# A change to a kernel

A Trainium2 kernel in Tile for eight cores. Each change is traced through the code before it is run; then its result is given, and at the end why.

## The inputs

From the reference program:

~~~python
kernel_name = 'mk_sandwich_d1_jaxref_r4_e464f4'
def setup_float32(seed: int=0):
    np.random.seed(seed)
    _w = jnp.asarray
    def _L0_attn_setup():
        import jax, jax.numpy as jnp
        import numpy as np
        EPS = 1e-06
        N_HEADS = 16
        def _stable_softmax(x):
            x_max = jax.lax.stop_gradient(jnp.max(x, axis=-1, keepdims=True))
            exp_x = jnp.exp(jnp.clip(x - x_max, -50.0, 50.0))
            return exp_x / (jnp.sum(exp_x, axis=-1, keepdims=True) + EPS)
        key = jax.random.key(0)
        k1, k2, k3 = jax.random.split(key, 3)
        B, S, D = (2, 512, 256)
        x = jax.random.normal(k1, (B, S, D), dtype=jnp.float32)
        Wqkv = jax.random.normal(k2, (3 * D, D), dtype=jnp.float32) * 0.02
        Wout = jax.random.normal(k3, (D, D), dtype=jnp.float32) * (0.02 / np.sqrt(2))
        return {'x': x, 'Wqkv': Wqkv, 'Wout': Wout}
    _L0_attn_in = _L0_attn_setup()
    def _L0_ffn_setup():
        import jax, jax.numpy as jnp
        import numpy as np
        D_IN, D_HID = (256, 1024)
        def _ternary(key, shape):
            return jax.random.randint(key, shape, -1, 2).astype(jnp.float32)
        def _tlin(x, w, s):
            return jnp.einsum('bsi,oi->bso', x, w) * s
        key = jax.random.key(0)
        ks = jax.random.split(key, 12)
        inv = lambda fan: 1.0 / np.sqrt(fan).astype(np.float32)
        return {'x': jax.random.normal(ks[0], (4, 512, D_IN), dtype=jnp.float32), 'w1_w': _ternary(ks[1], (D_HID, D_IN)), 'w1_s': jax.random.uniform(ks[2], (D_HID,), dtype=jnp.float32) * inv(D_IN), 'w2_w': _ternary(ks[3], (D_HID, D_IN)), 'w2_s': jax.random.uniform(ks[4], (D_HID,), dtype=jnp.float32) * inv(D_IN), 'h1_w': _ternary(ks[5], (D_HID, D_HID)), 'h1_s': jax.random.uniform(ks[6], (D_HID,), dtype=jnp.float32) * inv(D_HID), 'h2_w': _ternary(ks[7], (D_HID, D_HID)), 'h2_s': jax.random.uniform(ks[8], (D_HID,), dtype=jnp.float32) * inv(D_HID), 'w3_w': _ternary(ks[9], (D_IN, D_HID)), 'w3_s': jax.random.uniform(ks[10], (D_IN,), dtype=jnp.float32) * inv(D_HID)}
    _L0_ffn_in = _L0_ffn_setup()
    _d = {'L0_attn_x': _L0_attn_in['x'], 'L0_attn_Wqkv': _L0_attn_in['Wqkv'], 'L0_attn_Wout': _L0_attn_in['Wout'], 'L0_ffn_w1_w': _L0_ffn_in['w1_w'], 'L0_ffn_w1_s': _L0_ffn_in['w1_s'], 'L0_ffn_w2_w': _L0_ffn_in['w2_w'], 'L0_ffn_w2_s': _L0_ffn_in['w2_s'], 'L0_ffn_h1_w': _L0_ffn_in['h1_w'], 'L0_ffn_h1_s': _L0_ffn_in['h1_s'], 'L0_ffn_h2_w': _L0_ffn_in['h2_w'], 'L0_ffn_h2_s': _L0_ffn_in['h2_s'], 'L0_ffn_w3_w': _L0_ffn_in['w3_w'], 'L0_ffn_w3_s': _L0_ffn_in['w3_s']}
    _x0 = _d['L0_attn_x']
    _d['L0_attn_x'] = jax.random.normal(jax.random.fold_in(jax.random.key(0), 1), (4, 1024, 256), dtype=_x0.dtype)
    del _x0
    return _d
def setup_inputs():
    return {k: jnp.asarray(v).astype(jnp.bfloat16) for k, v in setup_float32(0).items()}
~~~

## The kernel

This version passes the check below.

~~~python
import contextlib
import concourse.bass as bass
import concourse.tile as tile
from concourse import mybir
BF = mybir.dt.bfloat16
F32 = mybir.dt.float32
ALU = mybir.AluOpType
ACT = mybir.ActivationFunctionType
PSUM = bass.MemoryType.PSUM
ET = mybir.EngineType
def input_shard_spec():
    return {"L0_attn_x": (("core_a", "core_b"), None, None)}
def kernel(tc, ins, outs):
    with contextlib.ExitStack() as es:
        Kernel(tc, ins, outs[0], es).run()
SB = (3, 2)
MC = 4
class Kernel:
    def __init__(self, tc, ins, out, es):
        self.tc, self.nc, self.ins, self.out = tc, tc.nc, ins, out
        pool = lambda **k: es.enter_context(tc.tile_pool(**k))
        self.cp = pool(name="const", bufs=1)
        self.wk = pool(name="work", bufs=2)
        self.pp = pool(name="pt", bufs=3)
        self.ps_s = pool(name="ps_s", bufs=1, space=PSUM)
        self.ps_av = pool(name="ps_av", bufs=1, space=PSUM)
        self.ps_m = pool(name="ps_m", bufs=2, space=PSUM)
    def run(self):
        engines = {ET.PE, ET.Activation, ET.DVE, ET.Pool}
        with self.tc.manual_schedule(engines=engines):
            self.loads()
            self.consts()
            self.main()
            self.gather()
    def loads(self):
        nc, cp, ins = self.nc, self.cp, self.ins
        x = ins["L0_attn_x"][0, :, :]
        self.xs = xs = cp.tile([128, 8, 256], BF, name="xs")
        xv = x.rearrange("(h i p) d -> p i h d", h=2, p=128)
        for i0, n in ((0, 1), (1, 3)):
            for i in range(i0, i0 + n):
                nc.scalar.dma_start(out=xs[:, 2 * i:2 * i + 2, :], in_=xv[:, i, :, :])
        def wT(name, rows, cols):
            t = cp.tile([128, cols // 128, rows], BF, name=name + "T")
            nc.sync.dma_start_transpose(out=t[:], in_=ins[name][:, :])
            return t
        self.wqkvT = wT("L0_attn_Wqkv", 768, 256)
        self.sb = {}
        for n, w in (("w1", 1024), ("w2", 1024), ("h1", 1024), ("h2", 1024), ("w3", 256)):
            t = cp.tile([128, w], BF, name="sb_" + n)
            nc.sync.dma_start(out=t[:], in_=ins[f"L0_ffn_{n}_s"][:].unsqueeze(0).to_broadcast([128, w]))
            self.sb[n] = t
        self.woT = wT("L0_attn_Wout", 256, 256)
        self.raw = {}
        for n, r, c in (("w1", 1024, 256), ("w2", 1024, 256), ("h1", 1024, 1024), ("h2", 1024, 1024), ("w3", 256, 1024)):
            self.raw[n] = wT(f"L0_ffn_{n}_w", r, c)
        self.xo = cp.tile([128, 4, 256], BF, name="xo")
        off = nc.sync.snap(nc.sync.partition_id() % 2 * 512)
        nc.sync.dma_start(out=self.xo[:], in_=x[bass.ds(off, 512), :].rearrange("(t p) d -> p t d", p=128))
        self.half = nc.tensor.snap(nc.tensor.partition_id() % 2)
    def consts(self):
        nc, cp = self.nc, self.cp
        warm = cp.tile([128, 1], F32, name="warm")
        self.ones = cp.tile([128, 512], BF, name="ones")
        nc.vector.memset(self.ones[:], 1.0)
        self.mhalf = cp.tile([128, 1], F32, name="mhalf")
        nc.gpsimd.memset(self.mhalf[:], -0.5)
        nc.scalar.activation(out=warm[:], in_=self.mhalf[:], func=ACT.Exp)
        self.ident = ident = cp.tile([128, 128], BF, name="ident")
        nc.gpsimd.memset(ident[:], 1.0)
        nc.gpsimd.affine_select(out=ident[:], in_=ident[:], compare_op=ALU.is_equal, fill=0.0, base=0, pattern=[[-1, 128]], channel_multiplier=1)
        msk = cp.tile([128, 4, 2], F32, name="msk")
        nc.gpsimd.memset(msk[:], 1.0)
        nc.gpsimd.affine_select(out=msk[:], in_=msk[:], compare_op=ALU.is_ge, fill=0.0, base=0, pattern=[[-32, 4], [-16, 2]], channel_multiplier=1)
        nc.gpsimd.affine_select(out=msk[:], in_=msk[:], compare_op=ALU.is_ge, fill=0.0, base=15, pattern=[[32, 4], [16, 2]], channel_multiplier=-1)
        self.m2 = m2 = cp.tile([128, 2], F32, name="m2")
        nc.gpsimd.tensor_tensor(out=msk[:, 0:2, :], in0=msk[:, 0:2, :], in1=msk[:, 2:4, :], op=ALU.add)
        nc.gpsimd.tensor_tensor(out=m2[:], in0=msk[:, 0, :], in1=msk[:, 1, :], op=ALU.add)
        self.KT = cp.tile([128, 2, 1024], BF, name="KT")
        self.Qm = cp.tile([128, 2, 4, 2, 128], BF, name="Qm")
        self.V = cp.tile([128, 8, 16, 17], BF, name="V")
        nc.gpsimd.memset(self.V[:, :, :, 16:17], 1.0)
        self.xT = cp.tile([128, 2, 1024], BF, name="xT")
    def rstd(self, var, tag):
        r = self.wk.tile([128, 1], F32, name="r" + tag)
        self.nc.vector.tensor_scalar(out=var, in0=var, scalar1=1e-5, scalar2=None, op0=ALU.add)
        self.nc.gpsimd.tensor_tensor(out=r[:], in0=var, in1=self.mhalf[:], op=ALU.pow)
        return r[:]
    def stats(self, src, tag):
        nc, wk = self.nc, self.wk
        st = wk.tile([128, 6], F32, name="st" + tag)
        mv = wk.tile([128, 2], F32, name="mv" + tag)
        nc.vector.bn_stats(out=st[:], in_=src)
        nc.vector.bn_aggr(out=mv[:], in_=st[:])
        return mv[:, 0:1], self.rstd(mv[:, 1:2], tag)
    def p_stats(self, p):
        nc, wk = self.nc, self.wk
        mv = wk.tile([128, 2, 2], F32, name="mv1")
        sts = [wk.tile([128, 6], F32, name=f"st1{h}") for h in range(2)]
        for h in range(2):
            nc.vector.bn_stats(out=sts[h][:], in_=self.xs[:, 2 * p + h, :])
        for h in range(2):
            nc.vector.bn_aggr(out=mv[:, h, :], in_=sts[h][:])
        r = wk.tile([128, 2], F32, name="r1")
        nc.vector.tensor_scalar(out=mv[:, :, 1], in0=mv[:, :, 1], scalar1=1e-5, scalar2=None, op0=ALU.add)
        nc.gpsimd.tensor_tensor(out=r[:], in0=mv[:, :, 1], in1=self.mhalf[:].to_broadcast([128, 2]), op=ALU.pow)
        self.st1[p] = mv, r
    def p_norm(self, p):
        nc = self.nc
        mv, r = self.st1.pop(p)
        xn = self.wk.tile([128, 2, 256], BF, name="xn")
        pT = self.ps_m.tile([128, 2, 2, 128], BF, name="pm")
        for h in range(2):
            nc.vector.tensor_scalar(out=xn[:, h, :], in0=self.xs[:, 2 * p + h, :], scalar1=mv[:, h, 0:1], scalar2=r[:, h:h + 1], op0=ALU.subtract, op1=ALU.mult)
            for d in range(2):
                nc.tensor.transpose(out=pT[:, h, d, :], in_=xn[:, h, d * 128:(d + 1) * 128], identity=self.ident[:])
        self.pT[p] = pT
    def xT_of(self, p, d):
        return self.xT[:, d, :].rearrange("p (h t) -> p h t", h=2)[:, :, p * 128:(p + 1) * 128]
    def p_xT(self, p):
        self.nc.vector.tensor_copy(out=self.xT[:].rearrange("p d (h t) -> p h d t", h=2)[:, :, :, p * 128:(p + 1) * 128], in_=self.pT.pop(p)[:])
    def p_k(self, p):
        nc, W = self.nc, self.wqkvT
        pk = self.ps_m.tile([128, 2, 2, 128], F32, name="pm")
        for g in range(2):
            for d in range(2):
                nc.tensor.matmul(pk[:, g, :, :], lhsT=W[:, d, 256 + g * 128:256 + (g + 1) * 128], rhs=self.xT_of(p, d), start=d == 0, stop=d == 1)
        o = self.KT[:, :, p * 256:(p + 1) * 256].rearrange("p g (h t) -> p g h t", h=2)
        if p == 0:
            nc.scalar.copy(out=o, in_=pk[:])
        else:
            nc.vector.tensor_copy(out=o, in_=pk[:])
    def p_q(self, b):
        nc, W = self.nc, self.wqkvT
        pq = self.ps_m.tile([128, 2, 128], F32, name="pm")
        for d in range(2):
            rhs = self.xT[:, d, bass.ds(self.half * 512 + b * 128, 128)]
            for g in range(2):
                nc.tensor.matmul(pq[:, g, :], lhsT=W[:, d, g * 128:(g + 1) * 128], rhs=rhs, start=d == 0 and g == 0, stop=d == 1, skip_group_check=True)
        nc.vector.tensor_tensor(out=self.Qm[:, :, b, :, :], in0=pq[:].unsqueeze(2).to_broadcast([128, 2, 2, 128]),
                                in1=self.m2[:].unsqueeze(1).unsqueeze(3).to_broadcast([128, 2, 2, 128]), op=ALU.mult)
    def p_v(self, p):
        nc = self.nc
        pv = self.ps_m.tile([128, 2, 16, 16], F32, name="pm")
        for h in range(2):
            for d in range(2):
                nc.tensor.matmul(pv[:, h, :, :], lhsT=self.xT[:, d, h * 512 + p * 128:h * 512 + (p + 1) * 128], rhs=self.wqkvT[:, d, 512:768], start=d == 0, stop=d == 1)
        nc.vector.tensor_copy(out=self.V[:, 2 * p:2 * p + 2, :, 0:16], in_=pv[:])
    def prescale(self):
        for n in ("w1", "w2", "h1", "h2", "w3"):
            t = self.raw[n]
            for k in range(t.shape[1]):
                self.nc.vector.tensor_tensor(out=t[:, k, :], in0=t[:, k, :], in1=self.sb[n][:], op=ALU.mult)
                yield
    def s_unit(self, u, warm=0):
        nc = self.nc
        cs = self.units[u]
        n = len(cs)
        s = self.ps_s.tile([128, SB[u % 2], 512], F32, name=f"s{u % 2}")
        for _ in range(warm):
            nc.tensor.matmul(s[:, 0, 0:256], lhsT=self.ident[:], rhs=self.ones[:, 0:256], start=True, stop=True)
        for g in range(2):
            for i, (b, kt, j) in enumerate(cs):
                nc.tensor.matmul(s[:, i, g * 256:(g + 1) * 256], lhsT=self.KT[32 * j:32 * j + 32, g, kt * 128:(kt + 1) * 128],
                                 rhs=self.Qm[32 * j:32 * j + 32, g, b, :, :], start=True, stop=True)
        return s
    def exp_unit(self, u, s):
        n = len(self.units[u])
        P = self.pp.tile([128, 3, 2, 2, 128], BF, name="P")
        self.nc.scalar.activation(out=P[:, 0:n].rearrange("p a b c d -> p (a b c d)"), in_=s[:, 0:n].rearrange("p a b -> p (a b)"), func=ACT.Exp, scale=0.25)
        return P
    def av_combo(self, P, i, b, kt, j):
        nc = self.nc
        if kt == 0 and j == 0:
            self.av = self.ps_av.tile([128, 512], F32, name="av")[:, 0:272].rearrange("p (h d) -> p h d", d=17)
        for g in range(2):
            for h in range(2):
                H = g * 8 + 2 * j + h
                nc.tensor.matmul(self.av[:, H, :], lhsT=P[:, i, g, h, :], rhs=self.V[:, kt, H, :], start=(kt == 0 and j == 0 and g == 0 and h == 0),
                                 stop=(kt == 7 and j == 3 and g == 1 and h == 1), skip_group_check=True)
    def post(self, b, av):
        nc, wk, ps = self.nc, self.wk, self.ps_m
        den = wk.tile([128, 16], F32, name="den")
        nc.vector.tensor_scalar(out=den[:], in0=av[:, :, 16], scalar1=1e-6, scalar2=None, op0=ALU.add)
        rden = wk.tile([128, 16], F32, name="rden")
        nc.vector.reciprocal(out=rden[:], in_=den[:])
        o = wk.tile([128, 16, 16], BF, name="o")
        nc.vector.tensor_tensor(out=o[:], in0=av[:, :, 0:16], in1=rden[:].unsqueeze(2).to_broadcast([128, 16, 16]), op=ALU.mult)
        yield
        pT = ps.tile([128, 2, 128], BF, name="pm")
        of = o[:].rearrange("p h d -> p (h d)")
        for d in range(2):
            nc.tensor.transpose(out=pT[:, d, :], in_=of[:, d * 128:(d + 1) * 128], identity=self.ident[:])
        oT = wk.tile([128, 2, 128], BF, name="oT")
        nc.vector.tensor_copy(out=oT[:], in_=pT[:])
        yield
        pa = ps.tile([128, 256], F32, name="pm")
        for d in range(2):
            nc.tensor.matmul(pa[:], lhsT=oT[:, d, :], rhs=self.woT[:, d, :], start=d == 0, stop=d == 1)
        mu, r = self.stats(pa[:], "2")
        t = wk.tile([128, 256], F32, name="t2")
        nc.vector.tensor_scalar(out=t[:], in0=pa[:], scalar1=mu, scalar2=r, op0=ALU.subtract, op1=ALU.mult)
        x1 = wk.tile([128, 256], F32, name="x1", bufs=3)
        nc.vector.tensor_tensor(out=x1[:], in0=t[:], in1=self.xo[:, b, :], op=ALU.add)
        mu, r = self.stats(x1[:], "3")
        xn = wk.tile([128, 256], BF, name="xn3")
        nc.vector.tensor_scalar(out=xn[:], in0=x1[:], scalar1=mu, scalar2=r, op0=ALU.subtract, op1=ALU.mult)
        yield
        yield
        pT = ps.tile([128, 2, 128], BF, name="pm")
        for d in range(2):
            nc.tensor.transpose(out=pT[:, d, :], in_=xn[:, d * 128:(d + 1) * 128], identity=self.ident[:])
        x1T = wk.tile([128, 2, 128], BF, name="x1T", bufs=3)
        nc.vector.tensor_copy(out=x1T[:], in_=pT[:])
        self.ready.append((b, x1, x1T))
    def ffn(self, b, x1, x1T):
        nc, wk, ps = self.nc, self.wk, self.ps_m
        R = self.raw
        last = b == 3
        hT = wk.tile([128, 8, 128], BF, name="hT")
        z = wk.tile([128, 8, 2, 128], F32, name="z")
        th = wk.tile([128, 8, 128], F32, name="th")
        def act1(m0, m1):
            nc.scalar.activation(out=th[:, m0:m1, :], in_=z[:, m0:m1, 0, :], func=ACT.Tanh, scale=0.5)
            nc.vector.scalar_tensor_tensor(out=th[:, m0:m1, :], in0=th[:, m0:m1, :], scalar=1.0, in1=z[:, m0:m1, 0, :], op0=ALU.add, op1=ALU.mult)
            nc.vector.scalar_tensor_tensor(out=hT[:, m0:m1, :], in0=th[:, m0:m1, :], scalar=0.5, in1=z[:, m0:m1, 1, :], op0=ALU.mult, op1=ALU.mult)
        for q in range(4):
            p1 = ps.tile([128, 2, 2, 128], F32, name="pm")
            for mi in range(2):
                m = q * 2 + mi
                for w, Wt in enumerate((R["w1"], R["w2"])):
                    for d in range(2):
                        nc.tensor.matmul(p1[:, mi, w, :], lhsT=Wt[:, d, m * 128:(m + 1) * 128], rhs=x1T[:, d, :], start=d == 0, stop=d == 1)
            nc.vector.tensor_copy(out=z[:, q * 2:q * 2 + 2, :, :], in_=p1[:])
            yield 530
            if last:
                act1(q * 2, q * 2 + 2)
        if not last:
            yield self.wait(1)
            act1(0, 8)
        if not last:
            yield self.wait(1)
        cur = hT
        for li, Wt in enumerate((R["h1"], R["h2"])):
            nxt = wk.tile([128, 8, 128], BF, name=f"g{li}")
            pre = None if last else wk.tile([128, 8, 128], F32, name=f"pre{li}")
            for m2 in range(8 // MC):
                p = ps.tile([128, MC, 128], F32, name="pm")
                for m in range(MC):
                    mm = m2 * MC + m
                    for k in range(8):
                        nc.tensor.matmul(p[:, m, :], lhsT=Wt[:, k, mm * 128:(mm + 1) * 128], rhs=cur[:, k, :], start=k == 0, stop=k == 7)
                    if m < MC - 1:
                        yield 530
                o = (nxt if last else pre)[:, m2 * MC:(m2 + 1) * MC, :]
                if last:
                    nc.scalar.activation(out=o, in_=p[:], func=ACT.Gelu)
                else:
                    nc.vector.tensor_copy(out=o, in_=p[:])
                yield 530
            if not last:
                self.pending.append((pre, nxt))
                self.windows += 1
                w = self.windows
                while self.wdone < w:
                    yield self.wait(1)
                yield self.wait(1)
            cur = nxt
        py = ps.tile([128, 256], F32, name="pm")
        for k in range(8):
            nc.tensor.matmul(py[:], lhsT=cur[:, k, :], rhs=R["w3"][:, k, :], start=k == 0, stop=k == 7)
        mu, r = self.stats(py[:], "4")
        t = wk.tile([128, 256], F32, name="t4")
        nc.vector.tensor_scalar(out=t[:], in0=py[:], scalar1=mu, scalar2=r, op0=ALU.subtract, op1=ALU.mult)
        nc.vector.tensor_tensor(out=self.fin[:, b, :], in0=t[:], in1=x1[:], op=ALU.add)
        yield 1060
    def wait(self, n):
        return ("wait", self.u + n)
    def window(self):
        for pre, nxt in self.pending:
            self.nc.scalar.activation(out=nxt[:].rearrange("p a b -> p (a b)"), in_=pre[:].rearrange("p a b -> p (a b)"), func=ACT.Gelu)
            self.wdone += 1
        self.pending = []
    def work(self, quota):
        used = 0
        while self.ready:
            self.workers.append([self.ffn(*self.ready.pop(0)), 0])
        while used < quota:
            run = [w for w in self.workers if w[1] <= self.u]
            if not run:
                return
            c = next(run[0][0], None)
            if c is None:
                self.workers.remove(run[0])
            elif isinstance(c, tuple):
                run[0][1] = c[1]
            else:
                used += c
    def main(self):
        self.fin = self.cp.tile([128, 4, 256], BF, name="fin")
        combos = [(b, kt, j) for b in range(4) for kt in range(8) for j in range(4)]
        self.units = []
        while combos:
            n = SB[len(self.units) % 2]
            self.units.append(combos[:n])
            combos = combos[n:]
        self.ready, self.workers, self.pending, posts = [], [], [], []
        self.windows = self.wdone = 0
        self.st1, nc = {}, self.nc
        scale = self.prescale()
        QUOTA, marks = 1000, [32 + 26, 64 + 26, 96 + 26]
        n = len(self.units)
        warm = self.ps_s.tile([128, SB[1], 512], F32, name="s1")
        for _ in range(12):
            nc.tensor.matmul(warm[:, 0, :], lhsT=self.ones[:, 0:128], rhs=self.ones[:], start=True, stop=True)
        def fill(k):
            for _ in range(k):
                nc.tensor.matmul(warm[:, 0, 0:256], lhsT=self.ones[:, 0:128], rhs=self.ones[:, 0:256], start=True, stop=True)
        self.pT = {}
        self.p_stats(0)
        self.p_norm(0)
        self.p_stats(1)
        fill(2)
        self.p_xT(0)
        self.p_k(0)
        self.p_q(0)
        self.p_norm(1)
        fill(3)
        s = {0: self.s_unit(0)}
        self.p_xT(1)
        st = [(2, self.p_k, 1), (5, self.p_v, 0), (6, self.p_stats, 2), (8, self.p_norm, 2), (8, self.p_xT, 2), (10, self.p_v, 1), (12, self.p_k, 2),
              (12, self.p_stats, 3), (15, self.p_norm, 3), (15, self.p_xT, 3), (16, self.p_v, 2), (20, self.p_k, 3), (23, self.p_v, 3),
              (26, self.p_q, 1), (28, self.p_q, 2), (30, self.p_q, 3)]
        pend, done = [], 0
        for u in range(n):
            self.u = u
            if u + 1 < n:
                s[u + 1] = self.s_unit(u + 1, warm=int(done < 36))
            P = self.exp_unit(u, s.pop(u))
            done = sum(len(c) for c in self.units[:u + 1])
            while st and st[0][0] <= done:
                _, fn, arg = st.pop(0)
                fn(arg)
            posts = [p for p in posts if next(p, 0) != 0]
            todo, pend = pend, [(P, i, *c) for i, c in enumerate(self.units[u])]
            for item in todo:
                self.av_combo(*item)
                if item[3] == 7 and item[4] == 3:
                    posts.append(self.post(item[2], self.av))
                    next(posts[-1])
            if done >= 32:
                next(scale, None)
                next(scale, None)
            if marks and done >= marks[0]:
                marks.pop(0)
                self.window()
            self.work(QUOTA)
        for item in pend:
            self.av_combo(*item)
        posts.append(self.post(3, self.av))
        while posts or self.ready or self.workers:
            self.u += 1
            posts = [p for p in posts if next(p, 0) != 0]
            self.window()
            self.work(QUOTA)
    def gather(self):
        tc, nc = self.tc, self.nc
        fin = self.fin
        every = self.cp.tile([128, 8, 1024], BF, name="every")
        with tc.collective(replica_groups=[list(range(8))], shared_outs=[every[:]], sems=1) as cc:
            (recv,) = cc.sems
            inc = cc.remote_dma_broadcast_einops(every[:], fin[:].rearrange("p b d -> p (b d)"), remote_sem=recv, repeat="R p f -> S p R f")
            cc.wait_inc(recv, inc, acquire=[every[:]])
        o4 = self.out[:, :, :].flatten_outer_dims().rearrange("(r b p) d -> p r b d", p=128, b=4)
        for r in range(8):
            eng = nc.sync if r % 2 == 0 else nc.scalar
            eng.dma_start(out=o4[:, r, :, :], in_=every[:, r, :].rearrange("p (b d) -> p b d", d=256))
~~~

## The check

Each version is built for the chip and then run in the instruction-level simulator with its race detector on. The run must end, and the outputs must be finite and agree with the reference within bounds. A version can fail by a data race, a semaphore race, a deadlock, NaN or inf, wrong values, a read of memory that it has not written, or a refusal by the build. The simulator fills memory that was never written with NaN and refuses most reads of bytes that still belong to an earlier tile. Tile gives a tile its slot at its first write; tiles of one tag take their slots in the order in which the code first writes them, while other ready work may be reordered; a deadlock over slots is found when the kernel is built.

## Change 1, to the kernel above

~~~diff
--- before.py
+++ after.py
@@ -13,18 +13,16 @@
 def kernel(tc, ins, outs):
     with contextlib.ExitStack() as es:
         Kernel(tc, ins, outs[0], es).run()
-SB = (3, 2)
-MC = 4
 class Kernel:
     def __init__(self, tc, ins, out, es):
         self.tc, self.nc, self.ins, self.out = tc, tc.nc, ins, out
         pool = lambda **k: es.enter_context(tc.tile_pool(**k))
         self.cp = pool(name="const", bufs=1)
         self.wk = pool(name="work", bufs=2)
-        self.pp = pool(name="pt", bufs=3)
-        self.ps_s = pool(name="ps_s", bufs=1, space=PSUM)
+        self.pp = pool(name="pt", bufs=6)
+        self.ps_s = pool(name="ps_s", bufs=3, space=PSUM)
         self.ps_av = pool(name="ps_av", bufs=1, space=PSUM)
-        self.ps_m = pool(name="ps_m", bufs=2, space=PSUM)
+        self.ps_m = pool(name="ps_m", bufs=1, space=PSUM)
     def run(self):
         engines = {ET.PE, ET.Activation, ET.DVE, ET.Pool}
         with self.tc.manual_schedule(engines=engines):
@@ -121,23 +119,30 @@
         self.nc.vector.tensor_copy(out=self.xT[:].rearrange("p d (h t) -> p h d t", h=2)[:, :, :, p * 128:(p + 1) * 128], in_=self.pT.pop(p)[:])
     def p_k(self, p):
         nc, W = self.nc, self.wqkvT
-        pk = self.ps_m.tile([128, 2, 2, 128], F32, name="pm")
+        if p == 0:
+            self.kq = self.s_slot()
+            pk = self.kq[:, 0, :].rearrange("p (g h t) -> p g h t", g=2, h=2)
+        else:
+            pk = self.ps_m.tile([128, 2, 2, 128], F32, name="pm")[:]
         for g in range(2):
             for d in range(2):
                 nc.tensor.matmul(pk[:, g, :, :], lhsT=W[:, d, 256 + g * 128:256 + (g + 1) * 128], rhs=self.xT_of(p, d), start=d == 0, stop=d == 1)
         o = self.KT[:, :, p * 256:(p + 1) * 256].rearrange("p g (h t) -> p g h t", h=2)
         if p == 0:
-            nc.scalar.copy(out=o, in_=pk[:])
+            nc.scalar.copy(out=o, in_=pk)
         else:
-            nc.vector.tensor_copy(out=o, in_=pk[:])
+            nc.vector.tensor_copy(out=o, in_=pk)
     def p_q(self, b):
         nc, W = self.nc, self.wqkvT
-        pq = self.ps_m.tile([128, 2, 128], F32, name="pm")
+        if b == 0:
+            pq = self.kq[:, 1, 0:256].rearrange("p (g t) -> p g t", g=2)
+        else:
+            pq = self.ps_m.tile([128, 2, 128], F32, name="pm")[:]
         for d in range(2):
             rhs = self.xT[:, d, bass.ds(self.half * 512 + b * 128, 128)]
             for g in range(2):
                 nc.tensor.matmul(pq[:, g, :], lhsT=W[:, d, g * 128:(g + 1) * 128], rhs=rhs, start=d == 0 and g == 0, stop=d == 1, skip_group_check=True)
-        nc.vector.tensor_tensor(out=self.Qm[:, :, b, :, :], in0=pq[:].unsqueeze(2).to_broadcast([128, 2, 2, 128]),
+        nc.vector.tensor_tensor(out=self.Qm[:, :, b, :, :], in0=pq.unsqueeze(2).to_broadcast([128, 2, 2, 128]),
                                 in1=self.m2[:].unsqueeze(1).unsqueeze(3).to_broadcast([128, 2, 2, 128]), op=ALU.mult)
     def p_v(self, p):
         nc = self.nc
@@ -147,27 +152,29 @@
                 nc.tensor.matmul(pv[:, h, :, :], lhsT=self.xT[:, d, h * 512 + p * 128:h * 512 + (p + 1) * 128], rhs=self.wqkvT[:, d, 512:768], start=d == 0, stop=d == 1)
         nc.vector.tensor_copy(out=self.V[:, 2 * p:2 * p + 2, :, 0:16], in_=pv[:])
     def prescale(self):
-        for n in ("w1", "w2", "h1", "h2", "w3"):
+        for n in ("w1", "w2", "h1", "h2"):
             t = self.raw[n]
             for k in range(t.shape[1]):
                 self.nc.vector.tensor_tensor(out=t[:, k, :], in0=t[:, k, :], in1=self.sb[n][:], op=ALU.mult)
                 yield
-    def s_unit(self, u, warm=0):
+        t = self.raw["w3"]
+        self.nc.vector.tensor_tensor(out=t[:], in0=t[:], in1=self.sb["w3"][:].unsqueeze(1).to_broadcast([128, 8, 256]), op=ALU.mult)
+    def s_slot(self):
+        return self.ps_s.tile([128, 2, 512], F32, name="s")
+    def s_pair(self, t, warm=0):
         nc = self.nc
-        cs = self.units[u]
-        n = len(cs)
-        s = self.ps_s.tile([128, SB[u % 2], 512], F32, name=f"s{u % 2}")
+        b, kt = divmod(t, 8)
+        ss = [self.s_slot(), self.s_slot()]
         for _ in range(warm):
-            nc.tensor.matmul(s[:, 0, 0:256], lhsT=self.ident[:], rhs=self.ones[:, 0:256], start=True, stop=True)
+            nc.tensor.matmul(ss[0][:, 0, 0:256], lhsT=self.ident[:], rhs=self.ones[:, 0:256], start=True, stop=True)
         for g in range(2):
-            for i, (b, kt, j) in enumerate(cs):
-                nc.tensor.matmul(s[:, i, g * 256:(g + 1) * 256], lhsT=self.KT[32 * j:32 * j + 32, g, kt * 128:(kt + 1) * 128],
+            for j in range(4):
+                nc.tensor.matmul(ss[j // 2][:, j % 2, g * 256:(g + 1) * 256], lhsT=self.KT[32 * j:32 * j + 32, g, kt * 128:(kt + 1) * 128],
                                  rhs=self.Qm[32 * j:32 * j + 32, g, b, :, :], start=True, stop=True)
-        return s
-    def exp_unit(self, u, s):
-        n = len(self.units[u])
-        P = self.pp.tile([128, 3, 2, 2, 128], BF, name="P")
-        self.nc.scalar.activation(out=P[:, 0:n].rearrange("p a b c d -> p (a b c d)"), in_=s[:, 0:n].rearrange("p a b -> p (a b)"), func=ACT.Exp, scale=0.25)
+        return ss
+    def exp_unit(self, s):
+        P = self.pp.tile([128, 2, 2, 2, 128], BF, name="P")
+        self.nc.scalar.activation(out=P[:].rearrange("p a b c d -> p (a b c d)"), in_=s[:].rearrange("p a b -> p (a b)"), func=ACT.Exp, scale=0.25)
         return P
     def av_combo(self, P, i, b, kt, j):
         nc = self.nc
@@ -197,9 +204,10 @@
         pa = ps.tile([128, 256], F32, name="pm")
         for d in range(2):
             nc.tensor.matmul(pa[:], lhsT=oT[:, d, :], rhs=self.woT[:, d, :], start=d == 0, stop=d == 1)
-        mu, r = self.stats(pa[:], "2")
         t = wk.tile([128, 256], F32, name="t2")
-        nc.vector.tensor_scalar(out=t[:], in0=pa[:], scalar1=mu, scalar2=r, op0=ALU.subtract, op1=ALU.mult)
+        nc.vector.tensor_copy(out=t[:], in_=pa[:])
+        mu, r = self.stats(t[:], "2")
+        nc.vector.tensor_scalar(out=t[:], in0=t[:], scalar1=mu, scalar2=r, op0=ALU.subtract, op1=ALU.mult)
         x1 = wk.tile([128, 256], F32, name="x1", bufs=3)
         nc.vector.tensor_tensor(out=x1[:], in0=t[:], in1=self.xo[:, b, :], op=ALU.add)
         mu, r = self.stats(x1[:], "3")
@@ -225,13 +233,13 @@
             nc.vector.scalar_tensor_tensor(out=th[:, m0:m1, :], in0=th[:, m0:m1, :], scalar=1.0, in1=z[:, m0:m1, 0, :], op0=ALU.add, op1=ALU.mult)
             nc.vector.scalar_tensor_tensor(out=hT[:, m0:m1, :], in0=th[:, m0:m1, :], scalar=0.5, in1=z[:, m0:m1, 1, :], op0=ALU.mult, op1=ALU.mult)
         for q in range(4):
-            p1 = ps.tile([128, 2, 2, 128], F32, name="pm")
+            p1 = self.bank(last)[:].rearrange("p (a b c) -> p a b c", a=2, b=2)
             for mi in range(2):
                 m = q * 2 + mi
                 for w, Wt in enumerate((R["w1"], R["w2"])):
                     for d in range(2):
                         nc.tensor.matmul(p1[:, mi, w, :], lhsT=Wt[:, d, m * 128:(m + 1) * 128], rhs=x1T[:, d, :], start=d == 0, stop=d == 1)
-            nc.vector.tensor_copy(out=z[:, q * 2:q * 2 + 2, :, :], in_=p1[:])
+            nc.vector.tensor_copy(out=z[:, q * 2:q * 2 + 2, :, :], in_=p1)
             yield 530
             if last:
                 act1(q * 2, q * 2 + 2)
@@ -243,41 +251,51 @@
         cur = hT
         for li, Wt in enumerate((R["h1"], R["h2"])):
             nxt = wk.tile([128, 8, 128], BF, name=f"g{li}")
-            pre = None if last else wk.tile([128, 8, 128], F32, name=f"pre{li}")
-            for m2 in range(8 // MC):
-                p = ps.tile([128, MC, 128], F32, name="pm")
-                for m in range(MC):
-                    mm = m2 * MC + m
-                    for k in range(8):
-                        nc.tensor.matmul(p[:, m, :], lhsT=Wt[:, k, mm * 128:(mm + 1) * 128], rhs=cur[:, k, :], start=k == 0, stop=k == 7)
-                    if m < MC - 1:
-                        yield 530
-                o = (nxt if last else pre)[:, m2 * MC:(m2 + 1) * MC, :]
-                if last:
-                    nc.scalar.activation(out=o, in_=p[:], func=ACT.Gelu)
-                else:
-                    nc.vector.tensor_copy(out=o, in_=p[:])
-                yield 530
-            if not last:
-                self.pending.append((pre, nxt))
+            if last:
+                banks = [self.bank(last).rearrange("p (m t) -> p m t", m=4) for _ in range(2)]
+                for k in range(8):
+                    for m in range(8):
+                        nc.tensor.matmul(banks[m // 4][:, m % 4, :], lhsT=Wt[:, k, m * 128:(m + 1) * 128], rhs=cur[:, k, :],
+                                         start=k == 0 and m % 4 == 0, stop=k == 7, skip_group_check=True)
+                    yield 530
+                for m in range(0, 8, 2):
+                    nc.scalar.activation(out=nxt[:, m:m + 2, :], in_=banks[m // 4][:, m % 4:m % 4 + 2, :], func=ACT.Gelu)
+            else:
+                pre = wk.tile([128, 8, 128], F32, name=f"pre{li}")
+                for m2 in range(2):
+                    p = self.bank(last).rearrange("p (m t) -> p m t", m=4)
+                    for m in range(4):
+                        mm = m2 * 4 + m
+                        for k in range(8):
+                            nc.tensor.matmul(p[:, m, :], lhsT=Wt[:, k, mm * 128:(mm + 1) * 128], rhs=cur[:, k, :], start=k == 0, stop=k == 7)
+                        if m < 3:
+                            yield 530
+                    nc.vector.tensor_copy(out=pre[:, m2 * 4:(m2 + 1) * 4, :], in_=p)
+                    yield 530
+                self.pending.append((pre, nxt, li, self.u))
                 self.windows += 1
                 w = self.windows
                 while self.wdone < w:
                     yield self.wait(1)
                 yield self.wait(1)
             cur = nxt
-        py = ps.tile([128, 256], F32, name="pm")
+        py = self.bank(last)[:, 0:256]
         for k in range(8):
-            nc.tensor.matmul(py[:], lhsT=cur[:, k, :], rhs=R["w3"][:, k, :], start=k == 0, stop=k == 7)
-        mu, r = self.stats(py[:], "4")
+            nc.tensor.matmul(py, lhsT=cur[:, k, :], rhs=R["w3"][:, k, :], start=k == 0, stop=k == 7)
         t = wk.tile([128, 256], F32, name="t4")
-        nc.vector.tensor_scalar(out=t[:], in0=py[:], scalar1=mu, scalar2=r, op0=ALU.subtract, op1=ALU.mult)
+        nc.vector.tensor_copy(out=t[:], in_=py)
+        mu, r = self.stats(t[:], "4")
+        nc.vector.tensor_scalar(out=t[:], in0=t[:], scalar1=mu, scalar2=r, op0=ALU.subtract, op1=ALU.mult)
         nc.vector.tensor_tensor(out=self.fin[:, b, :], in0=t[:], in1=x1[:], op=ALU.add)
         yield 1060
+    def bank(self, last):
+        if last:
+            return self.s_slot()[:, 0, :]
+        return self.ps_m.tile([128, 512], F32, name="pm")[:]
     def wait(self, n):
         return ("wait", self.u + n)
     def window(self):
-        for pre, nxt in self.pending:
+        for pre, nxt, _, _ in self.pending:
             self.nc.scalar.activation(out=nxt[:].rearrange("p a b -> p (a b)"), in_=pre[:].rearrange("p a b -> p (a b)"), func=ACT.Gelu)
             self.wdone += 1
         self.pending = []
@@ -298,66 +316,55 @@
                 used += c
     def main(self):
         self.fin = self.cp.tile([128, 4, 256], BF, name="fin")
-        combos = [(b, kt, j) for b in range(4) for kt in range(8) for j in range(4)]
-        self.units = []
-        while combos:
-            n = SB[len(self.units) % 2]
-            self.units.append(combos[:n])
-            combos = combos[n:]
         self.ready, self.workers, self.pending, posts = [], [], [], []
         self.windows = self.wdone = 0
         self.st1, nc = {}, self.nc
         scale = self.prescale()
-        QUOTA, marks = 1000, [32 + 26, 64 + 26, 96 + 26]
-        n = len(self.units)
-        warm = self.ps_s.tile([128, SB[1], 512], F32, name="s1")
-        for _ in range(12):
-            nc.tensor.matmul(warm[:, 0, :], lhsT=self.ones[:, 0:128], rhs=self.ones[:], start=True, stop=True)
+        QUOTA, n = 1450, 32
+        warm = self.s_slot()
         def fill(k):
             for _ in range(k):
                 nc.tensor.matmul(warm[:, 0, 0:256], lhsT=self.ones[:, 0:128], rhs=self.ones[:, 0:256], start=True, stop=True)
+        fill(24)
         self.pT = {}
         self.p_stats(0)
         self.p_norm(0)
         self.p_stats(1)
-        fill(2)
+        fill(3)
         self.p_xT(0)
         self.p_k(0)
         self.p_q(0)
         self.p_norm(1)
         fill(3)
-        s = {0: self.s_unit(0)}
+        s = {0: self.s_pair(0)}
         self.p_xT(1)
-        st = [(2, self.p_k, 1), (5, self.p_v, 0), (6, self.p_stats, 2), (8, self.p_norm, 2), (8, self.p_xT, 2), (10, self.p_v, 1), (12, self.p_k, 2),
-              (12, self.p_stats, 3), (15, self.p_norm, 3), (15, self.p_xT, 3), (16, self.p_v, 2), (20, self.p_k, 3), (23, self.p_v, 3),
-              (26, self.p_q, 1), (28, self.p_q, 2), (30, self.p_q, 3)]
-        pend, done = [], 0
-        for u in range(n):
-            self.u = u
-            if u + 1 < n:
-                s[u + 1] = self.s_unit(u + 1, warm=int(done < 36))
-            P = self.exp_unit(u, s.pop(u))
-            done = sum(len(c) for c in self.units[:u + 1])
-            while st and st[0][0] <= done:
-                _, fn, arg = st.pop(0)
+        steps = {0: [(self.p_k, 1), (self.p_v, 0)], 1: [(self.p_stats, 2), (self.p_norm, 2), (self.p_xT, 2), (self.p_v, 1)], 2: [(self.p_k, 2), (self.p_stats, 3)],
+                 3: [(self.p_norm, 3), (self.p_xT, 3), (self.p_v, 2)], 4: [(self.p_k, 3)], 5: [(self.p_v, 3), (self.p_q, 1)], 6: [(self.p_q, 2)], 7: [(self.p_q, 3)]}
+        pend = []
+        self.u = 0
+        def avs():
+            for P, i, b, kt, j in pend:
+                self.av_combo(P, i, b, kt, j)
+            if pend and pend[0][3] == 7:
+                posts.append(self.post(pend[0][2], self.av))
+                next(posts[-1])
+        for t in range(n):
+            self.u = t
+            Ps = [self.exp_unit(x) for x in s.pop(t)]
+            if t + 1 < n:
+                s[t + 1] = self.s_pair(t + 1, warm=4 if t < 12 else 0)
+            posts = [p for p in posts if next(p, 0) != 0]
+            for fn, arg in steps.get(t, ()):
                 fn(arg)
-            posts = [p for p in posts if next(p, 0) != 0]
-            todo, pend = pend, [(P, i, *c) for i, c in enumerate(self.units[u])]
-            for item in todo:
-                self.av_combo(*item)
-                if item[3] == 7 and item[4] == 3:
-                    posts.append(self.post(item[2], self.av))
-                    next(posts[-1])
-            if done >= 32:
+            avs()
+            pend = [(Ps[j // 2], j % 2, *divmod(t, 8), j) for j in range(4)]
+            if t >= 6:
                 next(scale, None)
                 next(scale, None)
-            if marks and done >= marks[0]:
-                marks.pop(0)
+            if any(li == 0 and at < t for _, _, li, at in self.pending):
                 self.window()
             self.work(QUOTA)
-        for item in pend:
-            self.av_combo(*item)
-        posts.append(self.post(3, self.av))
+        avs()
         while posts or self.ready or self.workers:
             self.u += 1
             posts = [p for p in posts if next(p, 0) != 0]
~~~

### Trace

1. Hunks, in order.
- Pools: `pt` 3→6, `ps_s` 1→3, `ps_m` 2→1; `SB` and `MC` go.
- `p_k(0)` and `p_q(0)` write `self.kq`, an "s" slot, banks 0 and 1 of it.
- `prescale` does w3 in one instruction with no yield after it.
- `s_unit` becomes `s_pair`: two "s" tiles per (b, kt). `exp_unit` takes one tile of two banks.
- `post` copies `pa` to `t` before the stats.
- `ffn`: banks come from `self.bank(last)`; the last block runs k outermost over two banks; other blocks keep four m per bank with yields between them; `pending` gains li and u; `py` is copied before the stats.
- `window` unpacks four fields.
- `main`: 32 steps, QUOTA 1450, `steps` table, `avs()`, window condition.

2. Space. PSUM: "s" is [128, 2, 512] F32 = 4096 B = 2 banks, times 3 = 6; av 1; pm 1; total 8 of 8. It fits. SBUF: P is 2048 B × 6 = 12288 B against 3072 × 3 = 9216 B, about 3 KiB more. Constants come to roughly 100 KiB and work tiles to roughly 62 KiB, far below the 208 KiB the Trainium skill gives (SBUF page).

3. "s" rotation. Number the tiles: warm #0, kq #1, pair 0 #2 and #3, pair t #(2+2t) and #(3+2t). #3 and #4 take the slots of warm and kq; the last access of warm is `fill(3)` just before `s_pair(0)`. kq's readers (scalar.copy, the Qm multiply) come before `s_pair(0)` too. #5 takes #2's, whose exp is issued in `Ps = [...]` before `s_pair(t + 1)`. Middle trip t=15: pair 16 is #34 and #35, needing #31 (pair 14, exp at t=14) and #32 (pair 15, exp just issued). `ss[0]` is written before `ss[1]` by warm or j=0. No cycle there.

4. kq flags: p_k(0) uses bank 0 with `start=d == 0` for each g, one column group completed before the next. p_q(0) uses bank 1, start only at d=0, g=0; g=1's bits are then clear, so it overwrites. Different banks, so neither clear touches the other. Values hold.

5. Prescale order against the FFN. w1 takes 2 yields at t=6, w2 t=7, h1 8 yields t=8..11, h2 t=12..15, w3 on the 21st `next` at t=16. All precede the readers if the FFN reaches w1 at t=12, h1 at t=15, h2 at t=19; the next step dates these. The w3 operand `[128, 8, 256]` broadcast over dim 1 is SBUF bf16 and legal; the first `py` comes after t=16.

6. Timeline of block 0. pend of t=7 has kt=7, so `avs()` at t=8 starts post(0) and runs it to its first yield. t=9: pT, oT. t=10: pa to xn. t=11: the second of two yields. t=12: x1T, then `ready.append`. Work at t=12: q0, q1, q2 use 530, 1060, 1590, stop at 1590 ≥ 1450. t=13: q3, then wait to 14. t=14: act1(0,8), wait to 15. t=15: layer li=0 begins. The dates of step 5 hold.

7. Does a single pm slot survive the yields inside a bank? In the non-last branch:
`p = self.bank(last).rearrange(...)`, `if m < 3: yield 530`, then after m=3 `nc.vector.tensor_copy(out=pre[...], in_=p)`.
`bank` for non-last gives `self.ps_m.tile([128, 512], F32, name="pm")`, and `ps_m` has bufs=1.
- t=15: m=0, 1, 2 of m2=0, used 1590, stop. p is open, m=3 missing.
- t=16: before work, `posts` is empty and `steps.get(16)` is empty; `avs()` handles pend of t=15 (kt=7) and starts post(1), whose first part reads av and writes den, rden, o, with no pm. Work: m=3 and the copy (530), then m2=1 takes a new pm tile, m=0 (1060), m=1 (1590), stop. This tile is open with m=2 and m=3 still to come.
- t=17: `posts = [p for p in posts if next(p, 0) != 0]` runs before `self.work(QUOTA)`. post(1) resumes: `pT = ps.tile([128, 2, 128], BF, name="pm")` and `nc.tensor.transpose(out=pT[:, d, :], ...)`.

8. What does that transpose wait for? The one pm slot, held by block 0's p until all of p's accessors are done. Those include 16 matmuls (m=2, 3) and the DVE copy, all written later at t=17 inside work. Could PE run those matmuls first? `manual_schedule(engines=engines)` names `ET.PE`, so PE keeps the written order on the face of it, and the matmuls stand behind the transpose. The Trainium skill's TensorE page says only LDWEIGHTS is pulled ahead and that matmuls stay in program order. The transpose waits for the slot, the slot for matmuls behind the transpose: a cycle. In the version before, two pm slots let post take the other one at such a point.

9. Does another tile of the tag soften this? The tag has one slot, so pT cannot be given anything but this slot; slots go in order of first write, and p's first write (t=16, m=0) is already past. An "s" slot cannot serve, being another pool. The cycle is independent of timing.

10. Remaining places. pm in p_norm/p_xT/p_k/p_v: p_norm(1)'s pT is read by `p_xT(1)` before p_k(1) writes pm; at t=1 p_norm(2), p_xT(2), p_v(1) follow in order; at t=3 p_norm(3), p_xT(3), p_v(2). None is left open. post's own pm tiles close before each yield. `pa` and `py` are copied at once.

11. Window condition: block 0 appends (li=0, at=17) and is served at t=18; its li=1 entry (at=21) is served when block 1's li=0 entry (at=27) opens the window at t=28. After the loop `window()` runs every turn, so no worker stalls for ever in Python.

12. Last block: `banks` are two "s" tiles, start only at k=0 with m%4 = 0; the other three m find clear bits and overwrite, then accumulate. The Gelu reads come after k=7 in order. Right values, no collision since the exps are over.

13. Weighing. The layout, flags and rotation of "s" are sound. The fault is the single pm slot with an accumulation bank held across a yield: at t=17 post(1)'s transpose is written between m=1 and m=2 of block 0's h1 bank. It is certain on the printed quotas and is met when the build assigns slots. The forecast is a deadlock found by the build. The only doubt is whether the manual schedule really holds PE to the written order.

Verdict before the run: it deadlocks (chance of passing: 6 in 100).

### Result

The version deadlocked.

~~~text
concourse.bass_interp.DeadlockException: Deadlock detected!
Tile pm_1083 (needed by I-1084, InstMatmult from kernel.py::200) is waiting for a slot of tag 'pm' (without tag= or offset=, a tile's tag is its name) of pool 'ps_m' (bufs=1); all of that tag's slots are held by pm_1052.
If the tiles on a line above must be live at the same time, raise bufs= for their tag or give some of them another tag.
Core 0, ins I-1085, InstMatmult from kernel.py::200 deadlocked waiting for instruction I-1084, InstMatmult from kernel.py::200 to start in instruction I-1085
Core 0, ins I-1087, InstTensorCopy from kernel.py::202 deadlocked waiting for instruction I-1085, InstMatmult from kernel.py::200 to complete in instruction I-1087
Core 0, ins I-1087, InstTensorCopy from kernel.py::202 deadlocked waiting for instruction I-1084, InstMatmult from kernel.py::200 to complete in instruction I-1087
Core 0, ins I-1089, InstMatmult from kernel.py::186 deadlocked waiting for instruction I-1085, InstMatmult from kernel.py::200 to start in instruction I-1089
Core 0, ins I-1090, InstMatmult from kernel.py::186 deadlocked waiting for instruction I-1089, InstMatmult from kernel.py::186 to start in instruction I-1090
Core 0, ins I-1091, InstMatmult from kernel.py::186 deadlocked waiting for instruction I-1089, InstMatmult from kernel.py::186 to start in instruction I-1091
Core 0, ins I-1092, InstMatmult from kernel.py::186 deadlocked waiting for instruction I-1090, InstMatmult from /opt
~~~

## Trying a fix

Step 7 already found this: pm_1083, the transpose target of I-1084 at line 200, wants the one slot of `ps_m`, held by pm_1052, block 0's open h1 bank. A repair must close every `ps_m` bank before its worker yields; PSUM is full, so `bufs=` cannot grow.

~~~diff
--- before.py
+++ after.py
@@ -269,8 +269,6 @@
                         for k in range(8):
                             nc.tensor.matmul(p[:, m, :], lhsT=Wt[:, k, mm * 128:(mm + 1) * 128], rhs=cur[:, k, :], start=k == 0, stop=k == 7)
-                        if m < 3:
-                            yield 530
                     nc.vector.tensor_copy(out=pre[:, m2 * 4:(m2 + 1) * 4, :], in_=p)
-                    yield 530
+                    yield 2120
                 self.pending.append((pre, nxt, li, self.u))
                 self.windows += 1
~~~

All 32 matmuls of a bank and the copy out of it are now written before control returns, so every pm slot is free for `post`. The charge of 2120 gives one bank a turn, and block 0 still queues its entries at t=17 and t=21. The last block keeps two of three "s" slots open, but nobody else uses them then. Space is unchanged. A second fault in the final branch, hidden by the deadlock, is the remaining risk and looks small. Chance of passing: 88 in 100.

The patched version passed the check.

The run confirms that no tile of the `pm` tag blocks the build any more and that no second fault lay behind the cycle; the patched version was not run on a chip. The patch cures the fault. Closing every bank before a yield is one repair and not, as the try says, a necessity: a bank may stay open across a yield as long as nothing written before its remaining accessors asks for the slot. The patch gives up interleaving attention and `post` work within a bank, and one turn's work can overshoot the quota of 1450 further. No other printed place leaves a `pm` tile open at a yield.

## Why change 1 failed

The rule comes from the message and the code: one slot, held until all accessors of its tile are done, cannot be requested by an instruction that stands ahead of one of those accessors on an ordered engine. `manual_schedule` fixes the order of PE, so the rest of the bank cannot overtake the transpose. Before the change the same yields stood inside a bank, protected by `ps_m` with `bufs=2`.

On a chip. The build stops while the instructions are being ordered, so no program exists and nothing reaches a chip.

The trace in hindsight. The forecast was right. Steps 7 and 8 decided it, with the right turn, the right pending matmuls and the right requester. A recount of steps 5, 6 and 11 gives the same turns for the failing version (h1 at t=15, appended at=17, at=21 and at=27). In the patched version block 0's entries stay at=17 and at=21, and block 1's first entry moves to at=26.

Step 2 is slightly low: "work tiles to roughly 62 KiB" comes to 65.5 KiB before the small statistics tiles; still far from the limit.

Step 8 rested PE's order on `manual_schedule` "on the face of it", and step 13 left it as the only doubt. The chain from I-1089 back to I-1085 and I-1084 settles it. The trace named no second fault, and the patched version showed none.

To carry over. When a change cuts the slots of a tag, list every yield between a tile's first write and its last access, and run the turn loop with its quota to see whether other code on an ordered engine needs more tiles of that tag live at the same time in between than there are slots left.
